# A change to a kernel

A Trainium2 kernel in raw Bass. Each change is traced through the code before it is run; then its result is given, and at the end why.

## The reference

~~~python
import numpy as np
import jax
import jax.numpy as jnp
def _softmax(x, axis=-1):
    return jax.nn.softmax(x, axis=axis)
def _gelu(x):
    return jax.nn.gelu(x, approximate=True)
def _silu(x):
    return jax.nn.silu(x)
def _sigmoid(x):
    return jax.nn.sigmoid(x)
def _layernorm(x, axis=-1, eps=1e-05):
    m = jnp.mean(x, axis=axis, keepdims=True)
    v = jnp.var(x, axis=axis, keepdims=True)
    return (x - m) / jnp.sqrt(v + eps)
def _scatter_add(tgt, idx, src, axis=0):
    return tgt.at[idx].add(src)
def _segment_sum(src, seg, n):
    return jax.ops.segment_sum(src, seg, n)
kernel_name = 'mk_seq_postln_d1_jaxref_r8_0a2040'
def setup_inputs(seed: int=0):
    np.random.seed(seed)
    _w = jnp.asarray
    def _L0_attn_setup():
        import jax, jax.numpy as jnp
        import numpy as np
        N_HEAD = 16
        PAGE_SIZE = 32
        ROPE_THETA = 10000.0
        def _rope_tables(T, D, dtype):
            inv = 1.0 / ROPE_THETA ** (np.arange(0, D, 2, dtype=np.float32) / D)
            ang = np.outer(np.arange(T, dtype=np.float32), inv)
            return (jnp.asarray(np.cos(ang), dtype), jnp.asarray(np.sin(ang), dtype))
        def _apply_rope(x, cos, sin):
            x1 = x[..., 0::2]
            x2 = x[..., 1::2]
            c = cos[None, :, None, :]
            s = sin[None, :, None, :]
            out = jnp.stack([x1 * c - x2 * s, x1 * s + x2 * c], axis=-1)
            return out.reshape(x.shape)
        key = jax.random.key(seed)
        ks = jax.random.split(key, 6)
        B, T, E = (2, 256, 128)
        L = E // 2
        sc = lambda fan: 1.0 / np.sqrt(fan)
        return {'x': jax.random.normal(ks[0], (B, T, E), jnp.float32), 'wq': jax.random.normal(ks[1], (E, E), jnp.float32) * sc(E), 'w_down': jax.random.normal(ks[2], (E, L), jnp.float32) * sc(E), 'wk_up': jax.random.normal(ks[3], (L, E), jnp.float32) * sc(L), 'wv_up': jax.random.normal(ks[4], (L, E), jnp.float32) * sc(L), 'wo': jax.random.normal(ks[5], (E, E), jnp.float32) * sc(E)}
    _L0_attn_in = _L0_attn_setup()
    def _L0_ffn_setup():
        import jax, jax.numpy as jnp
        import numpy as np
        D, H, O, E, TOPK = (128, 512, 128, 8, 2)
        B, S = (4, 128)
        key = jax.random.key(seed)
        ks = jax.random.split(key, 12)
        std = 0.02
        return {'hidden_states': jax.random.normal(ks[0], (B, S, D), dtype=jnp.float32), 'norm_weight': jnp.ones((D,), dtype=jnp.float32), 'router_w': jax.random.normal(ks[1], (E, D), dtype=jnp.float32) * std, 'sw1': jax.random.normal(ks[2], (D, H), dtype=jnp.float32) * (1.0 / np.sqrt(D)), 'sb1': jnp.zeros((H,), dtype=jnp.float32), 'sw2': jax.random.normal(ks[3], (H, O), dtype=jnp.float32) * (1.0 / np.sqrt(H)), 'sb2': jnp.zeros((O,), dtype=jnp.float32), 'ew1': jax.random.normal(ks[4], (E, D, H), dtype=jnp.float32) * (1.0 / np.sqrt(D)), 'eb1': jnp.zeros((E, H), dtype=jnp.float32), 'ew2': jax.random.normal(ks[5], (E, H, O), dtype=jnp.float32) * (1.0 / np.sqrt(H)), 'eb2': jnp.zeros((E, O), dtype=jnp.float32)}
    _L0_ffn_in = _L0_ffn_setup()
    _d = {'L0_attn_x': _L0_attn_in['x'], 'L0_attn_wq': _L0_attn_in['wq'], 'L0_attn_w_down': _L0_attn_in['w_down'], 'L0_attn_wk_up': _L0_attn_in['wk_up'], 'L0_attn_wv_up': _L0_attn_in['wv_up'], 'L0_attn_wo': _L0_attn_in['wo'], 'L0_ffn_norm_weight': _L0_ffn_in['norm_weight'], 'L0_ffn_router_w': _L0_ffn_in['router_w'], 'L0_ffn_sw1': _L0_ffn_in['sw1'], 'L0_ffn_sb1': _L0_ffn_in['sb1'], 'L0_ffn_sw2': _L0_ffn_in['sw2'], 'L0_ffn_sb2': _L0_ffn_in['sb2'], 'L0_ffn_ew1': _L0_ffn_in['ew1'], 'L0_ffn_eb1': _L0_ffn_in['eb1'], 'L0_ffn_ew2': _L0_ffn_in['ew2'], 'L0_ffn_eb2': _L0_ffn_in['eb2']}
    _x0 = _d['L0_attn_x']
    _d['L0_attn_x'] = jax.random.normal(jax.random.fold_in(jax.random.key(seed), 1), (8, 512, 128), dtype=_x0.dtype)
    del _x0
    return _d
def reference(L0_attn_x, L0_attn_wq, L0_attn_w_down, L0_attn_wk_up, L0_attn_wv_up, L0_attn_wo, L0_ffn_norm_weight, L0_ffn_router_w, L0_ffn_sw1, L0_ffn_sb1, L0_ffn_sw2, L0_ffn_sb2, L0_ffn_ew1, L0_ffn_eb1, L0_ffn_ew2, L0_ffn_eb2):
    def _L0_attn_ref(x, wq, w_down, wk_up, wv_up, wo):
        import jax, jax.numpy as jnp
        import numpy as np
        N_HEAD = 16
        PAGE_SIZE = 32
        ROPE_THETA = 10000.0
        def _rope_tables(T, D, dtype):
            inv = 1.0 / ROPE_THETA ** (np.arange(0, D, 2, dtype=np.float32) / D)
            ang = np.outer(np.arange(T, dtype=np.float32), inv)
            return (jnp.asarray(np.cos(ang), dtype), jnp.asarray(np.sin(ang), dtype))
        def _apply_rope(x, cos, sin):
            x1 = x[..., 0::2]
            x2 = x[..., 1::2]
            c = cos[None, :, None, :]
            s = sin[None, :, None, :]
            out = jnp.stack([x1 * c - x2 * s, x1 * s + x2 * c], axis=-1)
            return out.reshape(x.shape)
        B, T, E = x.shape
        H = N_HEAD
        D = E // H
        q = (x @ wq).reshape(B, T, H, D)
        lat = x @ w_down
        k = (lat @ wk_up).reshape(B, T, H, D)
        v = (lat @ wv_up).reshape(B, T, H, D)
        cos, sin = _rope_tables(T, D, x.dtype)
        q = _apply_rope(q, cos, sin)
        k = _apply_rope(k, cos, sin)
        scale = 1.0 / jnp.sqrt(jnp.asarray(D, x.dtype))
        scores = jnp.einsum('bqhd,bkhd->bhqk', q, k) * scale
        pages = jnp.arange(T) // PAGE_SIZE
        allowed = pages[None, :] <= pages[:, None]
        scores = jnp.where(allowed[None, None], scores, jnp.finfo(scores.dtype).min)
        attn = jax.nn.softmax(scores, axis=-1)
        out = jnp.einsum('bhqk,bkhd->bqhd', attn, v).reshape(B, T, E)
        return out @ wo
    def _L0_ffn_ref(hidden_states, norm_weight, router_w, sw1, sb1, sw2, sb2, ew1, eb1, ew2, eb2):
        import jax, jax.numpy as jnp
        import numpy as np
        D, H, O, E, TOPK = (128, 512, 128, 8, 2)
        B, S = (4, 128)
        b, s, d = hidden_states.shape
        var = jnp.mean(jnp.square(hidden_states), axis=-1, keepdims=True)
        normed = hidden_states * jax.lax.rsqrt(var + 1e-08) * norm_weight
        shared = jnp.maximum(normed @ sw1 + sb1, 0.0) @ sw2 + sb2
        flat = normed.reshape(-1, d)
        T = flat.shape[0]
        probs = jax.nn.sigmoid(flat @ router_w.T)
        scores, idx = jax.lax.top_k(probs, TOPK)
        w = scores / (jnp.sum(scores, axis=-1, keepdims=True) + 1e-06)
        comb = jnp.zeros((T, E), dtype=flat.dtype)
        comb = comb.at[jnp.arange(T)[:, None], idx].add(w)
        h = jnp.maximum(jnp.einsum('td,edh->teh', flat, ew1) + eb1[None, :, :], 0.0)
        eo = jnp.einsum('teh,eho->teo', h, ew2) + eb2[None, :, :]
        routed = jnp.einsum('teo,te->to', eo, comb)
        return shared + routed.reshape(b, s, -1)
    x = L0_attn_x
    x = _layernorm(x + _L0_attn_ref(x, L0_attn_wq, L0_attn_w_down, L0_attn_wk_up, L0_attn_wv_up, L0_attn_wo), axis=-1)
    x = _layernorm(x + _L0_ffn_ref(x, L0_ffn_norm_weight, L0_ffn_router_w, L0_ffn_sw1, L0_ffn_sb1, L0_ffn_sw2, L0_ffn_sb2, L0_ffn_ew1, L0_ffn_eb1, L0_ffn_ew2, L0_ffn_eb2), axis=-1)
    return x
_drawn_inputs = setup_inputs
def setup_inputs(seed=0):
    import zlib
    import numpy as np
    out = dict(_drawn_inputs(seed))
    spreads = {'L0_ffn_norm_weight': (1.0, 0.2),
     'L0_ffn_sb1': (0.0, 0.1),
     'L0_ffn_sb2': (0.0, 0.1),
     'L0_ffn_eb1': (0.0, 0.1),
     'L0_ffn_eb2': (0.0, 0.1)}
    factors = {}
    for name, (base, spread) in spreads.items():
        noise = np.random.default_rng([zlib.crc32(name.encode()), seed]).standard_normal(out[name].shape)
        drawn = base * np.exp(spread * noise) if base else spread * noise
        out[name] = jnp.asarray(drawn.astype(out[name].dtype))
    for name, factor in factors.items():
        out[name] = (out[name] * factor).astype(out[name].dtype)
    return out
~~~

## The kernel

This version passes the check below. Parts that the changes do not touch are left out, as marked.

~~~python
from contextlib import ExitStack
import numpy as np
import concourse.bass as bass
from concourse import mybir
F32 = mybir.dt.float32
BF16 = mybir.dt.bfloat16
F32R = mybir.dt.float32r
U32 = mybir.dt.uint32
ACT = mybir.ActivationFunctionType
ALU = mybir.AluOpType
AXIS_X = mybir.AxisListType.X
P = 128
N_HEAD = 16
PAGE = 32
ROPE_THETA = 10000.0
TOPK = 2
# ... lines 17 to 19 left out
HALF = 64
PARTS = 3
RUNS = [(0, 0, 3), (0, 1, 2), (0, 2, 1)]
# ... lines 23 to 26 left out
    def wait_ge(self, sem, value):
        if value > self.past.get(sem.name, 0):
            self.past[sem.name] = value
            self.engine.wait_ge(sem, value)
def due(starts, step, offset=0):
    return [b for b, first in starts.items() if first + offset == step]
def build(nc, x, xT_in, wq2, w_downT, wkv_up, wo, norm_weight, router_wT, sw1, sw2, sb2, b1T_in,
          ew1, ew2, eb2, rope_cos, rope_sin, stack_rows, ident_in, ident_bf_in,
          before_in, prior_in, region_in, thresholds_in, upto_in, tile_index_in, token_in, place_in, out):
    B, T, E = x.shape
    L = w_downT.shape[0]
    D = E // N_HEAD
# ... lines 39 to 41 left out
    NT = B * QT
    HT = H // P
    NP = N_HEAD // 2
    GH = 4
    NG = N_HEAD // GH
# ... lines 47 to 52 left out
    DEPTH = ROW_MASK + N_MASK
    assert DEPTH <= HALF
    SCALE = 1.0 / float(np.sqrt(D))
    VW = 32
    PAIR = 2 * D
    SLOTS = 10
    LAG = 34
    NSTACK = 3
    FT = 2 * P
    ROWS = NT * P + FT
# ... lines 63 to 66 left out
    NPROB = 14
    N_SHARED = NT // 2
    ROW_W = E + 4
    GROUPS = B * NG
    PER_B = NG * SLOTS
    PER_H = PER_B // 2
    END = GROUPS * SLOTS + LAG
    PROJECT = {(b, s): PER_B * b + (-52, -39)[s] for b in range(B) for s in range(2)}
    PROJECT[1, 1] = PROJECT[1, 0] + 6
    LOADS = {(b, s): PROJECT[b, s] + 13 for b in range(B) for s in range(2)}
    MAXIMA = {(b, half): PER_B * b + PER_H * (half + 1) for b in range(B) for half in range(2)}
    VALUES = {b: PER_B * b + 14 for b in range(B)}
    BASE = {b: LAG + PER_B * (b + 1) for b in range(B)}
# ... lines 80 to 87 stand in the diff
                      31, 32, 32, 33, 33, 34, 35, 40)
    OFFSETS[B - 1] = (1, 2, 3, 4, 4, 4, 4, 5, 6, 7, 8, 8, 9, 10, 10, 10, 10, 11, 11,
                      11, 11, 12, 12, 12, 13, 13, 14)
    LATE = (B - 2, B - 1)
    FINISH = {(name, b): BASE[b] + at for b in range(B) for name, at in zip(NAMES, OFFSETS[b], strict=True)}
    SCATTER = {(b, n): FINISH["scatter", b] + (2 * n if b < B - 3 else 2 * n // 3 if b == B - 1 else n)
               for b in range(B) for n in range(TOPK * QT)}
    SPLIT = {e: END + e // 2 for e in range(NE)}
    SPLIT_SHARED = END - PER_B
    CUM_FULL = FINISH["row", B - 3]
# ... lines 98 to 110 left out
    for b in range(B):
        n = place_of["shared", 2 * b + 1]
        FINAL[b] = max(SUMS + b, END + n + 2 if n >= N_EARLY else 0)
    BIAS = {b: END + N_EARLY + 2 + 2 * b for b in range(B)}
    FIRST, LAST = PROJECT[0, 0], FINAL[B - 1] + 2
    def unit_at(n):
        return units[n] if 0 <= n < N_UNITS else (None, None)
    def finishing(name, step):
# ... lines 119 to 136 stand in the diff
        to_act += [("router", b) for b in finishing("router", step)]
        to_dve += [("rank", b) for b in finishing("rank", step)]
        for key in to_act:
            ring_a[key] = len(ring_a)
        for key in to_dve:
            ring_d[key] = len(ring_d)
        if step >= END:
            for key in to_act + to_dve:
                tail[key] = len(tail)
    RING_A = len([key for key in ring_a if key not in tail])
    RING_D = len([key for key in ring_d if key not in tail])
    tail_keys = list(tail)
    pooled = {("setup", n): n for n in range(5)}
    for step in range(FIRST, LAST):
        for at, job in ((3, "rope"), (7, "rest1"), (8, "mid"), (9, "low")):
# ... lines 152 to 164 left out
    with ctx:
        def sb(name, shape, dt=F32, side="left"):
            return ctx.enter_context(nc.sbuf_tensor(name, shape, dt, side=side))
# ... lines 168 to 174 stand in the diff
        wq_sb = sb("wq_sb", [P, 2, E])
        wkv_sb = sb("wkv_sb", [P, 3, E])
        wo_sb = sb("wo_sb", [P, E])
# ... lines 178 to 194 left out
        before = sb("before", [P, NE, NE])
        W = H + HT * E
        Q_WORDS = K_WORDS = NP * T // 2
        S_WORDS = Q_WORDS + K_WORDS
        recycled = sb("recycled", [P, max(2 * S_WORDS, (NE + 1) * W)])
        w_sb = recycled[:, 0:(NE + 1) * W].rearrange("p (f w) -> p f w", w=W)
        FIRST_FFNS = S_WORDS // W
# ... lines 202 to 208 stand in the diff
        moments = sb("moments", [P, QT, 2])
        rstd = sb("rstd", [P, QT])
        rms = sb("rms", [P, QT])
# ... lines 212 to 220 left out
        row_f = sb("row_f", [P, TOPK, QT])
        gsum = sb("gsum", [P, QT])
        share = sb("share", [P, TOPK, QT])
# ... lines 224 to 232 stand in the diff
        stack_mem = [recycled[:, S_WORDS:2 * S_WORDS], stack1[:, :], recycled[:, 0:S_WORDS]]
        q_stack = [m[:, 0:Q_WORDS].bitcast(BF16).rearrange("p (j t) -> p j t", t=T) for m in stack_mem]
        k_stack = [m[:, Q_WORDS:S_WORDS].bitcast(BF16).rearrange("p (j t) -> p j t", t=T) for m in stack_mem]
        V_BLOCK = GH * VW + PAIR
        v_aug = [asb(f"v_aug{i}", [P, QT * 2, 2 * V_BLOCK]) for i in range(2)]
        v_of = [v[:, :, :].rearrange("p q (b w) -> p q b w", w=V_BLOCK)[:, :, :, 0:GH * VW]
                .rearrange("p q b (i c) -> p q b i c", c=VW) for v in v_aug]
        probs = asb("probs", [P, NPROB, T])
        xT = [asb(f"xT{i}", [P, T]) for i in range(NSTACK)]
        parts = [asb(f"parts{s}", [P, PARTS, T], BF16) for s in range(2)]
        mx = [asb(f"mx{i}", [P, N_HEAD, 8]) for i in range(2)]
# ... lines 244 to 281 left out
        s_a_full, s_a_done, s_d_full, s_d_done = (sem(n) for n in ("a_full", "a_done", "d_full", "d_done"))
        s_wq, s_cos, s_sin, s_wkv_in, s_late, s_weights, s_w_shared = (sem(n) for n in (
# ... lines 284 to 296 left out
        s_pv, s_outT = sem("pv"), sem("outT")
        s_norm, s_mom, s_xn = (sem(n) for n in ("norm", "mom", "xn"))
# ... lines 299 to 301 left out
        s_plan, s_table = sem("plan"), sem("table")
# ... lines 303 to 312 left out
        pe, act, dve, pool, sp = (Engine(e) for e in (nc.tensor, nc.scalar, nc.vector, nc.gpsimd, nc.sync))
# ... lines 314 to 317 left out
        def bank_of(*key):
            if key in tail:
# ... lines 320 to 326 stand in the diff
            return (s_a_done, ring_a[key] + 1) if key in ring_a else (s_d_done, ring_d[key] + 1)
        def bank_free(*key):
            if key in tail:
                k = tail[key]
# ... lines 331 to 337 stand in the diff
            return (s_xn, 6 * (b - LATE[0]) + 6) if b in LATE else pool_did("xn_lo", b)
        def load_of(b):
            return 16 * 2 * (PIECES + 1) * (b // NSTACK + 1)
        def maxima_of(b, half):
            return 32 * (2 * (b // NSTACK) + half + 1)
        def probs_at(G, s):
            return (G * SLOTS + s) % NPROB
        def pv_of_slot(G, s):
            return 4 * G + 1 + (0 if s < GH else 2 if s < 2 * GH else 3)
# ... lines 347 to 372 left out
        def stack_piece(b, s, n):
            n, hp = divmod(n, 2)
            first = RUNS[n][s]
# ... lines 376 to 379 left out
        def sync_program():
            dma = nc.sync.dma_start
# ... lines 382 to 405 left out
            def load_tile(u):
                full_only = u < N_FULL
                sp.wait_ge(s_table, 1 if full_only else 2)
                row = nc.sync.value_load(table[0:1, 1, u:u + 1], min_val=0, max_val=NE * ROWS)
                if not full_only:
                    sp.wait_ge(s_pad, 16 * (NE + 1))
                for i in range(2):
                    sp.wait_ge(s_scatter[i], 16 * TOPK * QT * (B // 2 - (1 if full_only else 0)))
                if u >= NBUF:
                    sp.wait_ge(s_turn, u - NBUF + 1)
                    sp.wait_ge(s_meta, 5 * (u - NBUF + 1))
                dma(x_in[u % NBUF][:, :, :], rows_of(xs_dram, row)).then_inc(s_xs[u % NBUF], 16)
# ... lines 418 to 421 left out
                    (tile_index[:, :, :], tile_index_in), (place[:, :], place_in)]
            assert len(late) * 16 == N_LATE
# ... lines 424 to 431 stand in the diff
            dma(ident_bf[:, :], ident_bf_in.bitcast(BF16)).then_inc(s_ident, 16)
            dma(ident[:, :], ident_in).then_inc(s_ident, 16)
            for step in range(FIRST, LAST):
                for b, half in due(MAXIMA, step, 7):
# ... lines 436 to 442 stand in the diff
                            ).then_inc(s_mld[b % NSTACK], 16)
                for b, s in due(PROJECT, step, 11):
                    if (b, s) != (0, 1):
                        sp.wait_ge(*pool_did("low", b, s))
                        dma(scr_qk[b, s].rearrange("(c p) t -> p c t", c=PARTS), parts[s][:, :, :]).then_inc(s_store[s], 16)
                for n in range(PIECES):
                    for b, s in due(LOADS, step, n):
                        if (b, s) != (0, 1):
                            if n == 0:
                                if s == 0 and b > 0:
                                    zero_rows(b)
                                sp.wait_ge(s_store[s], 16 * (b + 1))
                            dma(*stack_piece(b, s, n)).then_inc(s_stack[b % NSTACK], 16)
                for b in due(VALUES, step, 2):
                    if b + NSTACK < B:
                        sp.wait_ge(*full("values", b))
# ... lines 459 to 485 left out
                if step == PLAN:
# ... lines 487 to 489 left out
                    for e_ in range(NE):
                        first = nc.sync.value_load(region_end[0:1, e_:e_ + 1], min_val=0, max_val=NE * ROWS - FT)
# ... lines 492 to 499 left out
            for b in range(B):
                for k in range(TOPK):
                    first = k * NT * P + b * T
# ... lines 503 to 505 left out
            for b in range(B):
                sp.wait_ge(s_final, QT * (b + 1))
                dma(out_v[b], x_tok[:, b * QT:(b + 1) * QT, :]).then_inc(s_out, 16)
            sp.wait_ge(s_out, 16 * B)
        def tensor_program():
            mm, turn = nc.tensor.matmul, nc.tensor.transpose
            def exp_scores(G, s, i):
                b, g = divmod(G, NG)
                key = ("exp", G * SLOTS + s)
                plan = exp_plan(g, s)
                if i < len(plan):
                    h, kt, at = plan[i]
                    j, hp = divmod(h, 2)
                    rows = slice(HALF * hp, HALF * hp + DEPTH)
                    pe.wait_ge(*bank_free(*key))
                    pe.wait_ge(s_mld[b % NSTACK], maxima_of(b, g // 2))
                    ins = mm(bank_of(*key)[:, at:at + T - kt * P], k_stack[b % NSTACK][rows, j, kt * P:(kt + 1) * P],
                             q_stack[b % NSTACK][rows, j, kt * P:T], start=True, stop=True,
                             tile_position=(HALF * hp, 0))
                    if i == len(plan) - 1:
# ... lines 526 to 532 stand in the diff
                    j, hp = divmod(h, 2)
                    rows = slice(HALF * hp, HALF * hp + DEPTH)
                    width = (qt + 1) * P
# ... lines 536 to 545 stand in the diff
                a, second = divmod(g, 2)
                pe.wait_ge(*done("exp", G * SLOTS + {0: GH, 1: 2 * GH, 3: 2 * GH, 2: SLOTS}[kt] - 1))
                if kt == 0:
                    pe.wait_ge(s_outT, G // 2)
                    pe.wait_ge(*done("values", b))
                at = {0: (0, 0), 1: (GH, 0), 3: (GH, 3 * P)}
                for i in range(GH):
                    width = T - kt * P
                    s, c = (2 * GH + 1 - i % 2, 2 * P * (i // 2)) if kt == 2 else (at[kt][0] + (i ^ 1), at[kt][1])
                    window = GH * VW * second + VW * i
                    ins = mm(psum[VW * i:VW * (i + 1), PV_BANK, kt * P:T],
# ... lines 557 to 559 left out
                ins.then_inc(s_pv, 1)
            def hidden(n, w, xh, xl):
                for i in range(2):
                    bank = psum[:, (2 * n + i) % 4, :]
                    pe.wait_ge(s_g, 2 * (n - 2) + i + 1)
                    for c in range(2):
                        at = slice((2 * i + c) * P, (2 * i + c + 1) * P)
# ... lines 567 to 569 left out
                        ins = mm(dst, w[:, 1, at], xh, start=False, stop=True)
                    ins.then_inc(s_hid, 1)
            def project_out(n, w2):
                bank = psum[:, 4 + n % 2, :]
                pe.wait_ge(s_g, 2 * n + 2)
                pe.wait_ge(s_y, n - 1)
                for j in range(2):
                    for t4 in range(HT):
                        ins = mm(bank[:, j * P:(j + 1) * P], g_f[n % 2][:, t4, j * P:(j + 1) * P], w2[:, t4, :],
                                 start=(t4 == 0), stop=(t4 == HT - 1))
                ins.then_inc(s_o, 1)
# ... lines 581 to 590 stand in the diff
                    if sx == (at if X < GROUPS else 0) and 1 <= X <= GROUPS:
                        pv(X - 1, kt)
                for b, half in due(MAXIMA, step, 6):
                    key = ("maxima", b, half)
                    bank_bf = bank_of(*key).bitcast(BF16)
                    pe.wait_ge(*bank_free(*key))
                    pe.wait_ge(s_ident, 32)
                    pe.wait_ge(s_mneg, 5 * (2 * b + half + 1))
                    for j in range(QT):
                        ins = turn(bank_bf[0:PARTS * N_HEAD // 2, j * P:(j + 1) * P], m_parts[:, j, :], ident_bf[:, :])
                    ins.then_inc(s_a_full, 1)
                for b in due(VALUES, step):
                    key = ("values", b)
                    pe.wait_ge(*bank_free(*key))
                    pe.wait_ge(s_xT[b % NSTACK], 16 * (b // NSTACK + 1))
                    pe.wait_ge(*done("fold", 0))
                    for j in range(QT):
                        ins = mm(bank_of(*key)[:, j * P:(j + 1) * P], xT[b % NSTACK][:, j * P:(j + 1) * P],
                                 wkv_sb[:, 2, :], start=True, stop=True)
                    ins.then_inc(s_a_full, 1)
                if step == FIRST:
                    pe.wait_ge(s_wkv_in, 32)
                    mm(bank_of("fold", 0)[:, 0:3 * E], wd_in[:, :], wkv_in[:, :, :].rearrange("l k e -> l (k e)"),
                       start=True, stop=True).then_inc(s_a_full, 1)
                for b, s_ in due(PROJECT, step):
                    if s_ == 0:
                        pe.wait_ge(s_wq, 16)
# ... lines 618 to 642 stand in the diff
                for b in finishing("wo", step):
                    key = ("wo", b)
                    pe.wait_ge(*bank_free(*key))
                    pe.wait_ge(*done("attnT", b))
                    pe.wait_ge(s_late, N_LATE)
                    for j in range(QT):
                        ins = mm(bank_of(*key)[:, j * P:(j + 1) * P], attnT[:, j * P:(j + 1) * P],
                                 wo_sb[:, :], start=True, stop=True)
                    ins.then_inc(s_d_full, 1)
                for b in finishing("xnT", step):
                    key = ("xnT", b)
                    pe.wait_ge(*bank_free(*key))
                    pe.wait_ge(*xn_did(b))
                    for j in range(QT):
                        ins = turn(bank_of(*key)[:, j * P:(j + 1) * P], xn[b % 2][:, j, 0:E], ident[:, :])
                    ins.then_inc(s_a_full, 1)
                for b in finishing("router", step):
# ... lines 660 to 663 left out
                    for j in range(QT):
                        ins = mm(bank_of(*key)[:, j * NE:(j + 1) * NE], xnT[:, j * P:(j + 1) * P],
                                 rwT[:, :], start=True, stop=True)
                    ins.then_inc(s_a_full, 1)
                for b in finishing("rank", step):
# ... lines 669 to 674 left out
                    for j in range(QT):
                        ins = mm(ahead, (prior if j == 0 else ones)[:, :],
                                 chosen[:, QT - 1 - j:2 * QT - 1 - j, :].rearrange("p q n -> p (q n)"),
                                 start=(j == 0), stop=(j == QT - 1))
                    ins.then_inc(s_d_full, 1)
                n = step - END
                kind, u = unit_at(n + 1)
                if kind == "routed":
                    bank = psum[:, TURN_BANK, 0:FT]
                    pe.wait_ge(s_d_done, RING_D)
                    pe.wait_ge(s_xs[u % NBUF], 16 * (u // NBUF + 1))
                    pe.wait_ge(s_xlo, u)
                    turn(bank[:, 0:P], x_in[u % NBUF][:, 0, 0:E], ident[:, :])
                    turn(bank[:, P:2 * P], x_in[u % NBUF][:, 1, 0:E], ident[:, :]).then_inc(s_turn, 1)
                kind, u = unit_at(n)
# ... lines 690 to 695 stand in the diff
                if kind == "routed":
                    pe.wait_ge(s_xlo, u + 1)
                    pe.wait_ge(s_w1, u + 1)
                    hidden(n, w1_cur[u % 2], x_hi[u % 2][:, :], x_lo[u % 2][:, :])
                kind, u = unit_at(n - 1)
                if kind == "shared":
                    pe.wait_ge(s_d_done, RING_D)
# ... lines 703 to 706 left out
        def scalar_program():
            activate = nc.scalar.activation
            def relu(n, bias):
                for t4 in range(HT):
                    k, c = divmod(t4, 2)
                    act.wait_ge(s_hid, 2 * n + k + 1)
                    act.wait_ge(s_o, n - 1)
                    ins = activate(g_f[n % 2][:, t4, :], psum[:, (2 * n + k) % 4, c * FT:(c + 1) * FT],
                                   ACT.Relu, bias=bias(t4))
                    if c == 1:
                        ins.then_inc(s_g, 1)
            nc.scalar.dma_start(wq_sb[:, :, :], wq2).then_inc(s_wq, 16)
            for step in range(FIRST, LAST):
                X, sx, M, s = scores_at(step)
                if 0 <= X < GROUPS:
                    n = X * SLOTS + sx
                    if n >= NPROB:
                        act.wait_ge(s_pv, pv_of_slot(*divmod(n - NPROB, SLOTS)))
                    act.wait_ge(*full("exp", n))
                    activate(probs[:, probs_at(X, sx), :], bank_of("exp", n), ACT.Exp, scale=SCALE
                             ).then_inc(s_a_done, 1)
                if sx == (6 if X < GROUPS else 0) and 1 <= X <= GROUPS and X % 2 == 0:
# ... lines 729 to 735 stand in the diff
                    act.wait_ge(s_mst[half], 16 * b)
                    activate(mT[half][:, :],
                             bank_of("maxima", b, half).bitcast(BF16)[0:PARTS * N_HEAD // 2, 0:T], ACT.Copy
                             ).then_inc(s_a_done, 1)
                for b in due(VALUES, step):
                    act.wait_ge(*full("values", b))
                    act.wait_ge(*pool_did("setup", 3))
                    act.wait_ge(s_pv, 4 * NG * (b - 1))
                    activate(v_of[b % 2][:, :, :, :, 0:D],
                             bank_of("values", b).rearrange("p (q b i d) -> p q b i d", q=2 * QT, b=2, d=D),
                             ACT.Copy).then_inc(s_a_done, 1)
                if step == FIRST:
                    act.wait_ge(*full("fold", 0))
                    activate(wkv_sb[:, :, :].rearrange("p k e -> p (k e)"), bank_of("fold", 0)[:, 0:3 * E], ACT.Copy
                             ).then_inc(s_a_done, 1)
# ... lines 751 to 814 left out
                for b in due(FINAL, step, 1):
                    act.wait_ge(s_frstd, 2 * b + 2)
                    for t in range(b * QT, (b + 1) * QT):
                        activate(x_tok[:, t, :], x_tok[:, t, :], ACT.Identity, bias=f_shift[:, t:t + 1],
                                 scale=f_rstd[:, t:t + 1]).then_inc(s_final, 1)
        def vector_program():
# ... lines 821 to 905 left out
            for step in range(FIRST, LAST):
                if step == LAG + PER_B + 30:
                    dve.wait_ge(s_late, N_LATE)
                    v.tensor_scalar(rwT[:, :], rwT_raw[:, :], nw_col[:, 0:1], None, ALU.mult)
                    v.tensor_copy(filled[:, :], region[:, :]).then_inc(s_setup, 1)
                    for r in range(NBUF):
                        ins = v.tensor_scalar(spill[:, r, :], place[:, :], float(TOPK * NT * P + FT * r), None,
# ... lines 913 to 939 stand in the diff
                        dve.wait_ge(*full("maxima", b - (half == 0), 1 - half))
                    v.tensor_copy(part(0), m).then_inc(s_mneg, 1)
                    dve.wait_ge(s_mneg, at + 2)
                    v.tensor_tensor(m_rest[:, :, :], m, part(0), ALU.subtract).then_inc(s_mneg, 1)
                    dve.wait_ge(s_mneg, at + 3)
                    v.tensor_copy(part(1), m_rest[:, :, :]).then_inc(s_mneg, 1)
# ... lines 946 to 965 stand in the diff
                                        ).then_inc(s_first, 1)
                        dve.wait_ge(s_first, 2)
                        v.tensor_copy(parts[1][:, slot(1, 1), :], raw[1][:, :]).then_inc(s_first, 1)
# ... lines 969 to 988 stand in the diff
                    dve.wait_ge(s_x[b], 16)
                    v.tensor_tensor(rows, bank_of("wo", b).rearrange("p (q e) -> p q e", q=QT), rows, ALU.add
                                    ).then_inc(s_d_done, 1)
                for k in range(2):
                    for b in finishing(f"stats{k}", step):
                        dve.wait_ge(*done("wo", b))
# ... lines 995 to 1004 left out
                for b in finishing("xn", step):
                    if b in LATE:
                        at = 6 * (b - LATE[0])
# ... lines 1008 to 1197 left out
        def gpsimd_program():
            g = nc.gpsimd
            for i in range(2):
# ... lines 1201 to 1203 left out
                g.memset(v_of[i][:, :, :, :, D:D + 1], 1.0).then_inc(s_pool, 1)
            pool.wait_ge(s_pool, 4)
            g.memset(minus_half[:, :], -0.5).then_inc(s_pool, 1)
            for step in range(FIRST, LAST):
# ... lines 1208 to 1214 stand in the diff
                        pool.wait_ge(s_pool, pooled["rest1", b, s_])
                        pool.wait_ge(s_high, 2 * b + s_ + 1)
                        g.tensor_tensor(raw[s_][:, :], turned[s_][:, :], parts[s_][:, slot(s_, 0), :], ALU.subtract
                                        ).then_inc(s_pool, 1)
                for b, s_ in due(PROJECT, step, 8):
                    if (b, s_) != (0, 1):
                        pool.wait_ge(s_pool, pooled["mid", b, s_])
                        g.tensor_copy(parts[s_][:, slot(s_, 1), :], raw[s_][:, :]).then_inc(s_pool, 1)
                for b, s_ in due(PROJECT, step, 9):
                    if (b, s_) != (0, 1):
                        pool.wait_ge(s_pool, pooled["low", b, s_])
                        g.tensor_tensor(parts[s_][:, slot(s_, 2), :], raw[s_][:, :], parts[s_][:, slot(s_, 1), :], ALU.subtract
                                        ).then_inc(s_pool, 1)
                for b in finishing("norm", step):
                    var = moments[:, :, 1]
                    rows = x_tok[:, b * QT:(b + 1) * QT, :]
                    at = iter(range(8))
# ... lines 1232 to 1312 left out
    pair, half, d = np.meshgrid(np.arange(N_HEAD // 2), np.arange(2), np.arange(E // N_HEAD), indexing="ij")
    return (pair * 2 * (E // N_HEAD) + half * (E // N_HEAD) + d).transpose(2, 1, 0).ravel()
def laid_out(inputs):
    x, wq, wk, wo = (inputs[f"L0_attn_{n}"] for n in ("x", "wq", "wk_up", "wo"))
    E = x.shape[2]
    cols = columns(E)
    rows = wo.reshape(2, 2, 4, E // N_HEAD, E).transpose(0, 2, 1, 3, 4).reshape(E, E)
# ... lines 1320 to 1330 left out
    D = E // N_HEAD
# ... lines 1332 to 1335 left out
    pair = (cols % D) // 2
    sign = np.where(cols % 2 == 0, -1.0, 1.0).astype(np.float32)
    rope_cos = np.ascontiguousarray(cos[:, pair].T)
    rope_sin = np.ascontiguousarray((sin[:, pair] * sign).T)
# ... lines 1340 to 1361 left out
def kernel(**inputs):
# ... lines 1363 to 1375 left out
    B, T, E = inputs["L0_attn_x"].shape
# ... lines 1377 to 1382 left out
~~~

## The check

Each version is built for the chip and then run in the instruction-level simulator with its race detector on. The run must end, and the outputs must be finite and agree with the reference within bounds. A version can fail by a data race, a semaphore race, a deadlock, NaN or inf, wrong values, a read of memory that it has not written, or a refusal by the build. The simulator fills memory that was never written with NaN and refuses most reads of bytes that still belong to an earlier tile. The race detector takes semaphore waits and drains, with what follows from them, as order. Queue order serves between TensorE's matmuls and transposes, except in the row-tile case below; on another engine it does not order a compute instruction's write after an earlier compute instruction's read, whatever the distance. It also counts as data races, when nothing orders them, two engines on one PSUM bank and 32-partition quadrant, reads included; two matmuls from different row tiles of one tiling mode into one bank and quadrant; and two Pool instructions in which different Q7 cores both read or both write the same 16 partitions, the cores being counted from each operand's start partition. A wait on an engine's compute instruction covers its earlier compute instructions. Most reads of SBUF or PSUM bytes last written under another tensor's name are refused, padding included.

## Change 1, to the kernel above

~~~diff
--- before.py
+++ after.py
@@ -80,8 +80,8 @@
     NAMES = ("heads0", "heads1", "attnT", "wo", "stats0", "stats1", "aggr", "norm", "xn", "token", "xnT", "low",
              "router", "gate", "above", "equal", "earlier", "either", "order", "chosen", "share", "total", "rank",
              "scaled", "row", "rows", "scatter")
-    OFFSETS = dict.fromkeys(range(B - 3), (10, 11, 15, 19, 20, 21, 22, 26, 34, 39, 41, 44, 46, 49, 50, 51, 52, 53, 54,
-                                           55, 56, 57, 58, 58, 59, 60, 62))
+    OFFSETS = dict.fromkeys(range(B - 3), (10, 11, 15, 18, 20, 21, 22, 26, 34, 39, 41, 44, 48, 64, 68, 69, 70, 71, 72,
+                                           75, 76, 76, 78, 78, 80, 81, 83))
     OFFSETS[B - 3] = (10, 11, 15, 19, 20, 21, 22, 26, 34, 34, 37, 39, 40, 42, 43, 44, 45, 46, 47,
                       48, 49, 50, 50, 51, 52, 53, 54)
     OFFSETS[B - 2] = (7, 8, 11, 13, 14, 14, 15, 16, 21, 21, 24, 25, 26, 28, 29, 29, 30, 30, 31,
@@ -119,18 +119,22 @@
         return [b for b in range(B) if FINISH[name, b] == step]
     def scores_at(step):
         return (*divmod(step - LAG, SLOTS), *divmod(step, SLOTS))
+    def max_key(n):
+        return "max", n - n % 2
+    def heads_key(b, c):
+        return ("heads", b, c) if FINISH["heads0", b] >= END else ("heads", b)
     ring_a, ring_d, tail = {}, {}, {}
     for step in range(FIRST, LAST):
         X, sx, M, s = scores_at(step)
         to_act = [("exp", X * SLOTS + sx)] if 0 <= X < GROUPS else []
-        to_dve = [("max", M * SLOTS + s)] if 0 <= M < GROUPS else []
+        to_dve = [max_key(M * SLOTS + s)] if 0 <= M < GROUPS and s % 2 == 0 else []
         to_act += [("maxima", b, half) for b, half in due(MAXIMA, step, 6)]
         to_act += [("values", b) for b in due(VALUES, step)]
         to_act += [("fold", 0)] if step == FIRST else []
         for b, s in due(PROJECT, step):
-            to_dve += [("plain", b, s), ("swapped", b, s)]
+            to_dve += [("project", b, s)]
         for c in range(2):
-            to_dve += [("heads", b, c) for b in finishing(f"heads{c}", step)]
+            to_dve += [heads_key(b, c) for b in finishing(f"heads{c}", step) if heads_key(b, c) not in ring_d]
         to_act += [("attnT", b) for b in finishing("attnT", step)]
         to_dve += [("wo", b) for b in finishing("wo", step)]
         to_act += [("xnT", b) for b in finishing("xnT", step)]
@@ -168,7 +172,7 @@
         def sem(name):
             return ctx.enter_context(nc.semaphore(name))
         psum = ctx.enter_context(nc.psum_tensor("psum", [P, 8, 512], F32))
-        A_BANKS, D_BANKS, PV_BANK, TURN_BANK, TAIL_BANK = (0, 1, 2, 3), (4, 5, 6), 7, 6, 7
+        A_BANKS, D_PAIRS, PV_BANK, TURN_BANK, TAIL_BANK = (0, 1, 2), (3, 5), 7, 6, 7
         x_tok = sb("x_tok", [P, NT, E])
         ident = sb("ident", [P, P])
         ident_bf = sb("ident_bf", [P, P], BF16)
@@ -202,7 +206,7 @@
         xnT_hi = sb("xnT_hi", [P, NT, P], F32R)
         xnT_lo = sb("xnT_lo", [P, NT, P], F32R)
         outT = sb("outT", [P, 2, T])
-        rsum = sb("rsum", [P, 2 * N_HEAD])
+        rsum = sb("rsum", [P, 4 * N_HEAD])
         attn = sb("attn", [P, QT, E])
         attnT = sb("attnT", [P, T])
         stats = sb("stats", [P, QT, 6])
@@ -224,9 +228,9 @@
         att = ExitStack()
         def asb(name, shape, dt=F32):
             return att.enter_context(nc.sbuf_tensor(name, shape, dt))
-        cos_sb, sin_sb = asb("cos_sb", [P, T]), asb("sin_sb", [P, T])
-        raw = [asb(f"raw{s}", [P, T]) for s in range(2)]
-        turned = [asb(f"turned{s}", [P, T]) for s in range(2)]
+        rope_sb = asb("rope_sb", [P, 2, T])
+        both = [asb(f"both{s}", [P, 2, T]) for s in range(2)]
+        raw, turned = ([a[:, i, :] for a in both] for i in range(2))
         wd_in = asb("wd_in", [L, P])
         wkv_in = asb("wkv_in", [L, 3, E])
         stack1 = asb("stack1", [P, S_WORDS])
@@ -320,7 +324,10 @@
                 return psum[:, TAIL_BANK, :]
             if key in ring_a:
                 return psum[:, A_BANKS[ring_a[key] % len(A_BANKS)], :]
-            return psum[:, D_BANKS[ring_d[key] % len(D_BANKS)], :]
+            return pair_of_banks(*key)[:, 0, :]
+        def pair_of_banks(*key):
+            first = D_PAIRS[ring_d[key] % len(D_PAIRS)]
+            return psum[:, first:first + 2, :]
         def full(*key):
             return (s_a_full, ring_a[key] + 1) if key in ring_a else (s_d_full, ring_d[key] + 1)
         def done(*key):
@@ -331,7 +338,7 @@
                 return done(*tail_keys[k - 1]) if k else (s_outT, 2 * B)
             if key in ring_a:
                 return s_a_done, ring_a[key] - len(A_BANKS) + 1
-            return s_d_done, ring_d[key] - len(D_BANKS) + 1
+            return s_d_done, ring_d[key] - len(D_PAIRS) + 1
         def xn_did(b):
             return (s_xn, 6 * (b - LATE[0]) + 5) if b in LATE else pool_did("xn", b)
         def xn_lo_did(b):
@@ -424,8 +431,8 @@
             dma(wd_in[:, :], w_downT).then_inc(s_wkv_in, 16)
             dma(wkv_in[:, :, :], wkv_up).then_inc(s_wkv_in, 16)
             load_xT(0)
-            dma(cos_sb[:, :], rope_cos).then_inc(s_cos, 16)
-            dma(sin_sb[:, :], rope_sin).then_inc(s_sin, 16)
+            dma(rope_sb[:, 0, :], rope_cos).then_inc(s_cos, 16)
+            dma(rope_sb[:, 1, :], rope_sin).then_inc(s_sin, 16)
             place_rows(0)
             zero_rows(0)
             load_xT(1)
@@ -436,7 +443,7 @@
                     sp.wait_ge(*done("maxima", b, half))
                     dma(scr_m[b, half], mT[half][:, :]).then_inc(s_mst[half], 16)
                     sp.wait_ge(s_mst[half], 16 * (b + 1))
-                    sp.wait_ge(*done("max", PER_B * b + PER_H * (half + 1) - 1))
+                    sp.wait_ge(*done(*max_key(PER_B * b + PER_H * (half + 1) - 1)))
                     for hp in range(2):
                         dma(q_stack[b % NSTACK][HALF * hp:HALF * hp + PARTS, 4 * half:4 * half + 4, :],
                             scr_m[b, half].rearrange("(c j h) t -> h c j t", c=PARTS, h=2)[hp]
@@ -526,7 +533,8 @@
                         ins.then_inc(s_a_full, 1)
             def max_scores(G, s, i):
                 b, g = divmod(G, NG)
-                key = ("max", G * SLOTS + s)
+                key = max_key(G * SLOTS + s)
+                bank = pair_of_banks(*key)[:, s % 2, :]
                 plan = max_plan(g, s)
                 if i < len(plan):
                     h, qt, at = plan[i]
@@ -536,10 +544,10 @@
                     pe.wait_ge(*bank_free(*key))
                     pe.wait_ge(s_rows_in[b % NSTACK], N_ROWS)
                     pe.wait_ge(s_stack[b % NSTACK], load_of(b))
-                    ins = mm(bank_of(*key)[:, at:at + width], q_stack[b % NSTACK][rows, j, qt * P:(qt + 1) * P],
+                    ins = mm(bank[:, at:at + width], q_stack[b % NSTACK][rows, j, qt * P:(qt + 1) * P],
                              k_stack[b % NSTACK][rows, j, 0:width], start=True, stop=True,
                              tile_position=(HALF * hp, 0))
-                    if i == len(plan) - 1:
+                    if i == len(plan) - 1 and s % 2:
                         ins.then_inc(s_d_full, 1)
             def pv(G, kt):
                 b, g = divmod(G, NG)
@@ -581,10 +589,13 @@
             for step in range(FIRST, LAST):
                 X, sx, M, s = scores_at(step)
                 for i in range(2):
-                    if 0 <= X < GROUPS:
+                    if 0 <= M < GROUPS and s % 2 == 0:
+                        max_scores(M, s, i)
+                        max_scores(M, s + 1, i)
+                for i in range(2):
+                    if 0 <= X < GROUPS and sx % 2 == 0:
                         exp_scores(X, sx, i)
-                    if 0 <= M < GROUPS:
-                        max_scores(M, s, i)
+                        exp_scores(X, sx + 1, i)
                 if sx == 9 and 0 <= X < GROUPS:
                     pv(X, 0)
                 for kt, at in ((1, 2), (3, 3), (2, 6)):
@@ -618,25 +629,28 @@
                     else:
                         pe.wait_ge(*done("fold", 0))
                     pe.wait_ge(s_xT[b % NSTACK], 16 * (b // NSTACK + 1))
-                    for n, what in enumerate(("plain", "swapped")):
-                        pe.wait_ge(*bank_free(what, b, s_))
-                        mm(bank_of(what, b, s_), (wq_sb, wkv_sb)[s_][:, n, :], xT[b % NSTACK][:, :],
-                           start=True, stop=True).then_inc(s_d_full, 1)
+                    pe.wait_ge(*bank_free("project", b, s_))
+                    for n in range(2):
+                        ins = mm(pair_of_banks("project", b, s_)[:, n, :], (wq_sb, wkv_sb)[s_][:, n, :],
+                                 xT[b % NSTACK][:, :], start=True, stop=True)
+                    ins.then_inc(s_d_full, 1)
                 for c in range(2):
                     for b in finishing(f"heads{c}", step):
-                        key = ("heads", b, c)
+                        key = heads_key(b, c)
+                        bank = bank_of(*key) if key in tail else pair_of_banks(*key)[:, c, :]
                         pe.wait_ge(*bank_free(*key))
                         pe.wait_ge(s_outT, 2 * (b + 1))
                         for j in range(2):
                             at = (2 * c + j) * P
                             for a in range(2):
-                                ins = turn(bank_of(*key)[:, (2 * j + a) * P:(2 * j + a + 1) * P],
+                                ins = turn(bank[:, (2 * j + a) * P:(2 * j + a + 1) * P],
                                            outT[:, a, at:at + P], ident[:, :])
-                        ins.then_inc(s_d_full, 1)
+                        if c or key in tail:
+                            ins.then_inc(s_d_full, 1)
                 for b in finishing("attnT", step):
                     key = ("attnT", b)
                     pe.wait_ge(*bank_free(*key))
-                    pe.wait_ge(*done("heads", b, 1))
+                    pe.wait_ge(*done(*heads_key(b, 1)))
                     for j in range(QT):
                         ins = turn(bank_of(*key)[:, j * P:(j + 1) * P], attn[:, j, :], ident[:, :])
                     ins.then_inc(s_a_full, 1)
@@ -690,6 +704,7 @@
                 if kind == "shared":
                     flat = lambda a: a[:, pair_of(u), :].rearrange("p q t -> p (q t)")
                     pe.wait_ge(s_a_done, RING_A)
+                    pe.wait_ge(s_d_done, RING_D)
                     pe.wait_ge(s_wlo0, 1)
                     pe.wait_ge(*xn_lo_did(u // 2))
                     hidden(n, w1_shared, flat(xnT_hi), flat(xnT_lo))
@@ -729,7 +744,7 @@
                     b, a = divmod(X // 2 - 1, 2)
                     act.wait_ge(s_pv, 4 * X)
                     if b >= 1:
-                        act.wait_ge(*full("heads", b - 1, 1))
+                        act.wait_ge(*full(*heads_key(b - 1, 1)))
                     activate(outT[:, a, :], psum[:, PV_BANK, :], ACT.Copy).then_inc(s_outT, 1)
                 for b, half in due(MAXIMA, step, 6):
                     act.wait_ge(*full("maxima", b, half))
@@ -913,27 +928,27 @@
                                               ALU.add)
                     ins.then_inc(s_spill, 1)
                 X, sx, M, s = scores_at(step)
-                if 0 <= M < GROUPS:
+                if 0 <= M < GROUPS and s % 2 == 0:
                     b, g = divmod(M, NG)
-                    key = ("max", M * SLOTS + s)
-                    bank = bank_of(*key)
+                    key = max_key(M * SLOTS + s)
+                    pair = pair_of_banks(*key)
                     h = max_plan(g, s)[0][0]
                     dve.wait_ge(*full(*key))
                     if s < GH:
-                        ins = v.tensor_reduce(mx[b % 2][:, h, 6:7], bank, AXIS_X, ALU.max)
+                        ins = v.tensor_reduce(mx[b % 2][:, h:h + 2, 6], pair, AXIS_X, ALU.max)
                     elif s < 2 * GH:
-                        ins = v.tensor_reduce(mx[b % 2][:, h, 0:4], bank.rearrange("p (a k) -> p a k", k=P),
+                        ins = v.tensor_reduce(mx[b % 2][:, h:h + 2, 0:4], pair.rearrange("p s (a k) -> p s a k", k=P),
                                               AXIS_X, ALU.max)
                     else:
-                        ins = v.tensor_reduce(mx[b % 2][:, h:h + 3:2, 4], bank.rearrange("p (h k) -> p h k", h=2),
-                                              AXIS_X, ALU.max)
+                        ins = v.tensor_reduce(mx[b % 2][:, h:h + GH, 4].rearrange("p (i s) -> p s i", s=2),
+                                              pair.rearrange("p s (i k) -> p s i k", i=2), AXIS_X, ALU.max)
                     ins.then_inc(s_d_done, 1)
                 for b, half in due(MAXIMA, step):
                     at = 5 * (2 * b + half)
                     heads = mx[b % 2][:, half * N_HEAD // 2:(half + 1) * N_HEAD // 2, :]
                     m = heads[:, :, 3:7].rearrange("p h q -> p q h")
                     part = lambda c: m_parts[:, :, c * N_HEAD // 2:(c + 1) * N_HEAD // 2]
-                    dve.wait_ge(*done("max", PER_B * b + PER_H * (half + 1) - 1))
+                    dve.wait_ge(*done(*max_key(PER_B * b + PER_H * (half + 1) - 1)))
                     v.tensor_reduce(heads[:, :, 5], heads[:, :, 0:3], AXIS_X, ALU.max).then_inc(s_mneg, 1)
                     dve.wait_ge(s_mneg, at + 1)
                     if b or half:
@@ -946,20 +961,17 @@
                     dve.wait_ge(s_mneg, at + 4)
                     v.tensor_tensor(part(2), m_rest[:, :, :], part(1), ALU.subtract).then_inc(s_mneg, 1)
                 for b, s_ in due(PROJECT, step):
-                    dve.wait_ge(*full("plain", b, s_))
+                    dve.wait_ge(*full("project", b, s_))
                     dve.wait_ge(s_cos, 16)
+                    dve.wait_ge(s_sin, 16)
                     if b >= 2 or (b, s_) == (1, 0):
                         dve.wait_ge(*pool_did("low", b - 1, s_))
                     elif b == 1:
                         dve.wait_ge(s_first, 4)
-                    v.tensor_tensor(raw[s_][:, :], bank_of("plain", b, s_), cos_sb[:, :], ALU.mult
-                                    ).then_inc(s_d_done, 1)
-                    dve.wait_ge(*full("swapped", b, s_))
-                    dve.wait_ge(s_sin, 16)
-                    v.tensor_tensor(turned[s_][:, :], bank_of("swapped", b, s_), sin_sb[:, :], ALU.mult
+                    v.tensor_tensor(both[s_][:, :, :], pair_of_banks("project", b, s_), rope_sb[:, :, :], ALU.mult
                                     ).then_inc(s_d_done, 1)
                     if (b, s_) == (0, 1):
-                        dve.wait_ge(*done("swapped", 0, 1))
+                        dve.wait_ge(*done("project", 0, 1))
                         v.tensor_tensor(turned[1][:, :], turned[1][:, :], raw[1][:, :], ALU.add).then_inc(s_first, 1)
                         dve.wait_ge(s_high, 2)
                         v.tensor_tensor(raw[1][:, :], turned[1][:, :], parts[1][:, slot(1, 0), :], ALU.subtract
@@ -969,20 +981,32 @@
                         dve.wait_ge(s_first, 3)
                         v.tensor_tensor(parts[1][:, slot(1, 2), :], raw[1][:, :], parts[1][:, slot(1, 1), :], ALU.subtract
                                         ).then_inc(s_first, 1)
+                for b in finishing("heads1", step):
+                    if heads_key(b, 1) not in tail:
+                        heads = pair_of_banks(*heads_key(b, 1)).rearrange("p s (h c) -> p (s h) c", c=PAIR)
+                        dve.wait_ge(*full(*heads_key(b, 1)))
+                        if b:
+                            dve.wait_ge(*done(*heads_key(b - 1, 1)))
+                        v.reciprocal(rsum[:, :], heads[:, :, D]).then_inc(s_norm, 1)
+                        dve.wait_ge(s_norm, b + 1)
+                        if b:
+                            dve.wait_ge(*full("attnT", b - 1))
+                        v.tensor_tensor(attn[:, :, :].rearrange("p j (h d) -> p (j h) d", d=D), heads[:, :, 0:D],
+                                        rsum[:, :].unsqueeze(2).broadcast_to([P, 4 * N_HEAD, D]),
+                                        ALU.mult).then_inc(s_d_done, 1)
                 for c in range(2):
                     for b in finishing(f"heads{c}", step):
-                        key = ("heads", b, c)
-                        heads = bank_of(*key).rearrange("p (h c) -> p h c", c=PAIR)
-                        dve.wait_ge(*full(*key))
-                        if c or b:
-                            dve.wait_ge(*(done("heads", b, 0) if c else done("heads", b - 1, 1)))
-                        v.reciprocal(rsum[:, :], heads[:, :, D]).then_inc(s_norm, 1)
-                        dve.wait_ge(s_norm, 2 * b + c + 1)
-                        if b:
+                        if heads_key(b, c) in tail:
+                            heads = bank_of("heads", b, c).rearrange("p (h c) -> p h c", c=PAIR)
+                            dve.wait_ge(*full("heads", b, c))
+                            dve.wait_ge(*done(*(heads_key(b, 0) if c else heads_key(b - 1, 1))))
+                            v.reciprocal(rsum[:, 0:2 * N_HEAD], heads[:, :, D]).then_inc(s_norm, 1)
+                            dve.wait_ge(s_norm, b + c + 1)
                             dve.wait_ge(*full("attnT", b - 1))
-                        v.tensor_tensor(attn[:, 2 * c:2 * c + 2, :].rearrange("p j (h d) -> p (j h) d", d=D),
-                                        heads[:, :, 0:D], rsum[:, :].unsqueeze(2).broadcast_to([P, 2 * N_HEAD, D]),
-                                        ALU.mult).then_inc(s_d_done, 1)
+                            v.tensor_tensor(attn[:, 2 * c:2 * c + 2, :].rearrange("p j (h d) -> p (j h) d", d=D),
+                                            heads[:, :, 0:D],
+                                            rsum[:, 0:2 * N_HEAD].unsqueeze(2).broadcast_to([P, 2 * N_HEAD, D]),
+                                            ALU.mult).then_inc(s_d_done, 1)
                 for b in finishing("wo", step):
                     rows = x_tok[:, b * QT:(b + 1) * QT, :]
                     dve.wait_ge(*full("wo", b))
@@ -1208,7 +1232,7 @@
                 for b, s_ in due(PROJECT, step, 3):
                     if (b, s_) != (0, 1):
                         pool.wait_ge(s_pool, pooled["rope", b, s_])
-                        pool.wait_ge(*done("swapped", b, s_))
+                        pool.wait_ge(*done("project", b, s_))
                         g.tensor_tensor(turned[s_][:, :], turned[s_][:, :], raw[s_][:, :], ALU.add).then_inc(s_pool, 1)
                 for b, s_ in due(PROJECT, step, 7):
                     if (b, s_) != (0, 1):
~~~

### Trace

1. Hunks, in order.
- `OFFSETS` for b < 5 changes late finishing steps.
- `max_key` and `heads_key` give one D-ring key per pair; `("project", b, s)` replaces two keys. The A-ring lists keep their form.
- A_BANKS shrinks from (0,1,2,3) to (0,1,2). D becomes pairs 3-4 and 5-6.
- `rsum` doubles. `rope_sb` and `both` merge earlier buffers.
- `pair_of_banks` is added, and `bank_free` uses the pair count.
- Sync: rope loads and the `max` wait are renamed.
- PE `max_scores` writes half a pair, with one `s_d_full` per two slots. The step loop issues max s, s+1 and exp sx, sx+1 at even slots. Project, heads and the shared-unit wait change.
- ACT: heads wait renamed.
- DVE: pair reductions, one rope product, one heads pass over two banks, and a tail variant.
- Pool: the rope wait is renamed.

2. Constants. B=8, NG=4, SLOTS=10, PER_B=40, PER_H=20, LAG=34, GROUPS=32, END=354. FIRST is -52. LAG and SLOTS are even, so sx even means step even.

3. Banks. A uses 0, 1, 2; D uses 3+4 and 5+6; PV uses 7. The two rings and PV are disjoint. `pair_of_banks` slices two adjacent banks of 512 fp32, and each matmul writes one of them, which keeps one matmul output within one bank. Closed.

4. D ring, max pairs. At step 0, PE writes slots 0 and 1 into the two halves, and only `if i == len(plan) - 1 and s % 2` increments `s_d_full`. That is one increment per key. Could slot 1's increment come before slot 0's last matmul, when their plans differ in length? The i loop runs max(s,i), max(s+1,i), and a longer plan for s would place an s matmul last. Pairs are (0,1), (2,3), (4,5), (6,7), (8,9), and the DVE branches `s < GH`, `s < 2 * GH` and else never split a pair. The body of `max_plan` is left out; the common reduction shape across both halves points to equal plans.

5. D ring order against other D keys. Project steps are 40b-52 (even) and 40b-39 (odd), with (1,1) at -6. PE issues max first within a step, then project, then heads, then wo, and the ring appends them likewise. Heads key for b=0: allocated at step 84, filled and drained at step 85. Could another D key be filled between? Step 85 is odd so it has no max key, and project steps are 28 or 1 mod 40. For b=5 the steps are 284 and 285. For b=6 they are 321 and 322, and max ends at step 318. Nothing intervenes.

6. Heads arithmetic. 1024 columns over PAIR=16 give 64 groups, and `rsum` has 64. `s_norm` waits are b+1 = 1..7, then for b=7 in the tail b+c+1 = 8, 9. The counts match. A single VectorE instruction here takes one PSUM tensor, with the other input in SBUF, which the one-PSUM-input limit in the Trainium skill's PSUM page allows.

7. Rope. The DVE product over `both` waits on `s_cos` and `s_sin`, each 16, and on the project pair. `raw` and `turned` are views of the same tensor, so no foreign name is read. Pool waits on `done("project", b, s_)`. Closed by that line.

8. A ring. The builder still makes, per step, `to_act = [("exp", X * SLOTS + sx)]`, then maxima, values, fold and the rest. Indices: fold 0 at step -52 → 0; values 0 at step 14 → 1; maxima (0,0) at step 26 → 2; exp 0 at step 34 → 3; exp 12 at step 46 → 15. Maxima (0,1) is due at MAXIMA 40 + 6 = 46 → 16. Exp 13 at step 47 → 17.

9. Does PE fill in that order? At step 46, X=1 and sx=2 is even, so PE now issues `exp_scores(X, sx, i)` and `exp_scores(X, sx + 1, i)` before reaching `for b, half in due(MAXIMA, step, 6)`. Exp 12 raises `s_a_full` to 16, exp 13 raises it to 17, and maxima (0,1) raises it to 18. ACT at step 46, after exp 12, runs `act.wait_ge(*full("maxima", b, half))`, that is `s_a_full` >= 17. Exp 13 meets it.

10. Is something else ordering the maxima copy? Between the exps and the transposes PE has pv(0,1), `bank_free` (a_done >= 14), `s_ident` and `s_mneg` >= 10. ACT has only the `s_a_full` wait and `act.wait_ge(s_mst[half], 16 * b)`, which is 0 for b=0. Neither names the transposes. ACT reads bank 16 % 3 = 1, partitions 0-23, while PE's transposes write bank 1, partitions 0-23, with no order after exp 13. `bank_free` orders PE only behind exp 10 (index 13), not behind this read. One engine's read and PE's write meet in one bank and quadrant unordered.

11. Can exp 13 be blocked so that the race hides? Its own bank is 17 % 3 = 2 and its free wait is a_done >= 15, met after exp 11 (index 14). It waits on `s_mld` for maxima (0,0) only, since b=0, g=1. It proceeds, so there is no deadlock here.

12. Other places of the same kind. Values 1 at step 54 sits between exp 20 and exp 21, and values steps 40b+14 are all even. Maxima steps are 20 apart and even. Early router steps such as 122 (74+48) are even too. AttnT at 89 and xnT at 115 are odd, and are filled in order. A cyclic wait would need three non-exp A keys on one even step; maxima fall on 6 or 26, values on 14 and the early router on 2 mod 40, so none collide there.

13. Before step 46: steps 34 to 44 hold exp keys only in the A ring, issued in ascending order. Maxima (0,0) at 26 and values 0 at 14 have no exp beside them. Nothing fails earlier in the printed lines.

14. All `s_a_full` increments come from PE in program order, so the defect is not competing increments but a threshold met by the wrong fill. The early ACT copy may also take stale exp scores as bf16 maxima parts, with wrong values or NaN following. The unordered PSUM access at step 46 comes first and is independent of timing, because no wait orders the pair. The forecast is a data race on PSUM bank 1 between ACT's maxima (0,1) copy and PE's transposes.

Verdict before the run: it fails with a data race (chance of passing: 4 in 100).

### Result

The version produced NaN or inf.

~~~text
NonfiniteError: psum has 29 nan elements, 0.23600260416666666%
~~~

## Trying a fix

Steps 9 and 10 found it: 29 NaN at 0.236% is 12288 elements, the 24 by 512 bf16 view of ACT's maxima copy, released by exp 13. One order in ring, PE and ACT would repair it. Pairing exps in builder and ACT keeps PE's pairs; renumbering alone would leave `s_a_done` misordered.

~~~diff
--- before.py
+++ after.py
@@ -127,5 +127,5 @@
     for step in range(FIRST, LAST):
         X, sx, M, s = scores_at(step)
-        to_act = [("exp", X * SLOTS + sx)] if 0 <= X < GROUPS else []
+        to_act = [("exp", X * SLOTS + sx + i) for i in range(2)] if 0 <= X < GROUPS and sx % 2 == 0 else []
         to_dve = [max_key(M * SLOTS + s)] if 0 <= M < GROUPS and s % 2 == 0 else []
         to_act += [("maxima", b, half) for b, half in due(MAXIMA, step, 6)]
@@ -734,11 +734,11 @@
             for step in range(FIRST, LAST):
                 X, sx, M, s = scores_at(step)
-                if 0 <= X < GROUPS:
-                    n = X * SLOTS + sx
-                    if n >= NPROB:
-                        act.wait_ge(s_pv, pv_of_slot(*divmod(n - NPROB, SLOTS)))
-                    act.wait_ge(*full("exp", n))
-                    activate(probs[:, probs_at(X, sx), :], bank_of("exp", n), ACT.Exp, scale=SCALE
-                             ).then_inc(s_a_done, 1)
+                if 0 <= X < GROUPS and sx % 2 == 0:
+                    for n in range(X * SLOTS + sx, X * SLOTS + sx + 2):
+                        if n >= NPROB:
+                            act.wait_ge(s_pv, pv_of_slot(*divmod(n - NPROB, SLOTS)))
+                        act.wait_ge(*full("exp", n))
+                        activate(probs[:, probs_at(*divmod(n, SLOTS)), :], bank_of("exp", n), ACT.Exp, scale=SCALE
+                                 ).then_inc(s_a_done, 1)
                 if sx == (6 if X < GROUPS else 0) and 1 <= X <= GROUPS and X % 2 == 0:
                     b, a = divmod(X // 2 - 1, 2)
~~~

At step 46 the ring, PE and ACT all run exp 12, exp 13, maxima (0,1), indices 15, 16, 17, so `s_a_full` >= 18 names the transposes and `s_a_done` counts the same order. The new risk is a cycle through `s_pv`, since ACT takes odd exps a step earlier; every reused probs slot was read at an earlier step. Left-out consumers or a second fault in the D pairs remain possible. Chance of passing: 85 in 100.

The patched version passed the check.

By the printed lines ring, PE and ACT now agree at step 46, and the run passed. They agree likewise at step 54 and the other even steps where another A key shares the step. The patch cures the fault and keeps PE's pairs. It gives up ACT's one exp per step: the odd exp now precedes the even step's maxima, values and `outT` copies. Neither hunk was tested alone, and the patched version was not run on a chip.

## Why change 1 failed

The deciding rule comes from the code: a wait for a key's ring index plus one on `s_a_full` covers that key's fill if the fill is among the first that many, as it is when PE fills in ring order. `s_a_done` covers a freed bank in the same way when ACT drains in that order. No other wait orders the maxima copy after its transposes. Before the change PE issued one exp per step and then the step's other A keys, as the ring line does.

A chip would be harmed: it has the same too-early wait. The copy can take stale scores, or overlap PE's writes in one bank and quadrant, which the Trainium skill's PSUM page lists as `PSUM_COLLISION`.

The trace in hindsight. Steps 8 to 11 reached the real cause, and their indices and thresholds recount correctly. Step 14 went wrong in the ranking: "The unordered PSUM access at step 46 comes first and is independent of timing". It assumed that the race report precedes the value check, though the same step named stale exp scores read as bf16.

The printed code made an early read possible. ACT can read once exp 13 is complete, while PE must still pass pv(0,1) and the `s_mneg` wait for 10 before its first transpose writes bank 1. Until then the bank holds exp 10's fp32 scores (index 13, 13 % 3 = 1). Seen as bf16, the 6144 low halves are nearly random bits; about one in 256 has an all-ones exponent, so about 24 NaN are expected, near the 29 reported. The code alone does not fix the timing, and no run shows whether the race detector would also have objected later.

Step 12 is right that xnT at 115 is odd, but its list leaves out b=6, whose xnT falls at 314 + 24 = 338. Step 338 therefore mismatches in the failing version as well, but this does not change the outcome, since step 46 comes first.

To carry over. When a change pairs up one engine's issue order around a counting semaphore, compare that order with the ring indices that the waits use. If a consumer is released early, ask what its first read holds, reinterpreted in the operand's dtype, before forecasting a race report.
